# A change to a kernel

A Trainium2 kernel in raw Bass. Each change is traced through the code before it is run; then its result is given, and at the end why.

## The inputs

From the reference program:

~~~python
kernel_name = 'mk_flamingo_gated_d4_seqx_r8_059d29'
~~~

The reference program's inputs, by name, type and shape:

~~~text
x: float32 [16, 128, 128]
ctx_1024: float32 [16, 128, 128]
mask_BxS2_bk0: bool [16, 128]
mask_BxSxS2_ik1: int32 [16, 128, 128]
g_xattn: float32 [4]
g_ffn: float32 [4]
L0_xattn_wq: float32 [128, 128]
L0_xattn_wk: float32 [128, 128]
L0_xattn_wv: float32 [128, 128]
L0_xattn_wo: float32 [128, 128]
L0_ffn_router_w: float32 [8, 128]
L0_ffn_router_b: float32 [8]
L0_ffn_expert_w: float32 [8, 128, 128]
L0_ffn_expert_b: float32 [8, 128]
L1_xattn_Wq: float32 [1024, 128]
L1_xattn_Wk: float32 [1024, 128]
L1_xattn_Wv: float32 [1024, 128]
L1_xattn_Wu: float32 [128, 1024]
L1_xattn_bu: float32 [128]
L1_xattn_qn_w: float32 [64]
L1_xattn_qn_b: float32 [64]
L1_xattn_kn_w: float32 [64]
L1_xattn_kn_b: float32 [64]
L1_ffn_Wr: float32 [128, 8]
L1_ffn_br: float32 [8]
L1_ffn_W_up: float32 [4, 128, 341]
L1_ffn_b_up: float32 [4, 341]
L1_ffn_W_down: float32 [8, 341, 128]
L1_ffn_b_down: float32 [8, 128]
L2_xattn_Wq: float32 [128, 1024]
L2_xattn_Wkv: float32 [128, 2048]
L2_xattn_Wout: float32 [1024, 128]
L2_xattn_b_out: float32 [128]
L2_ffn_gate_w1: float32 [128, 128]
L2_ffn_gate_b1: float32 [128]
L2_ffn_gate_w2: float32 [8, 128]
L2_ffn_gate_b2: float32 [8]
L2_ffn_W1: float32 [512, 128]
L2_ffn_b1: float32 [512]
L2_ffn_W2: float32 [128, 512]
L2_ffn_b2: float32 [128]
L2_ffn_TW1: float32 [8, 512, 128]
L2_ffn_Tb1: float32 [8, 512]
L2_ffn_TW2: float32 [8, 128, 512]
L2_ffn_Tb2: float32 [8, 128]
L3_xattn_gamma: float32 [128]
L3_xattn_beta: float32 [128]
L3_ffn_Wq: float32 [128, 128]
L3_ffn_Wk: float32 [128, 128]
L3_ffn_Wv: float32 [128, 128]
L3_ffn_Wo: float32 [128, 128]
L3_ffn_bo: float32 [128]
L3_ffn_Wr: float32 [128, 8]
L3_ffn_We1: float32 [8, 128, 512]
L3_ffn_be1: float32 [8, 512]
L3_ffn_We2: float32 [8, 512, 128]
L3_ffn_be2: float32 [8, 128]
L3_ffn_ln1_g: float32 [128]
L3_ffn_ln1_b: float32 [128]
L3_ffn_ln2_g: float32 [128]
L3_ffn_ln2_b: float32 [128]
~~~

## The kernel

This version passes the check below. Parts that the changes do not touch are left out, as marked.

~~~python
from contextlib import ExitStack
import numpy as np
import concourse.bass as bass
from concourse import mybir
F32 = mybir.dt.float32
I32 = mybir.dt.int32
U32 = mybir.dt.uint32
U8 = mybir.dt.uint8
BF16 = mybir.dt.bfloat16
ALU = mybir.AluOpType
ACT = mybir.ActivationFunctionType
AX = mybir.AxisListType
B, S, D = 16, 128, 128
H = 16
# ... lines 15 to 17 left out
TOP = 4
LOG_EXP = "natural_log_exp_and_others"
def await_count(engine, semaphore, count):
    engine.wait_ge(semaphore, count)
    if not isinstance(count, int):
        engine.nop(nofuse=True)
class Item:
    def __init__(self, turn, offset, unroll, total):
        self.turn, self.offset, self.unroll = turn, offset, unroll
        self.number = turn * unroll + offset
        self.alive = not isinstance(turn, int) or 0 <= self.number < total
# ... lines 29 to 37 left out
    def slot(self, buffers):
        return self.offset % buffers
    def part(self, parts):
        return self.turn * (self.unroll // parts) + self.offset // parts, self.offset % parts
    def older_than(self, k):
        return not isinstance(self.turn, int) or self.number >= k
def sweep(engine, total, unroll, depth, body):
    head = min(-(-(depth + max(2, unroll)) // unroll) * unroll, total)
    def step(turn, phase):
        body(lambda lag: Item(turn, phase - lag, unroll, total))
    for n in range(head):
        step(n // unroll, n % unroll)
    if total > head:
        with engine.Fori(head // unroll, total // unroll) as turn:
            for phase in range(unroll):
                step(turn, phase)
    for n in range(total, total + depth):
        step(n // unroll, n % unroll)
def col(tensor, index, width=128):
    if isinstance(index, int):
        return tensor[:, index * width:(index + 1) * width]
    return tensor[:, bass.ds(index * width, width)]
class Norm:
    def __init__(self, nc, ctx, name, shared, eps=EPS):
        self.nc, self.k, self.eps = nc, shared, eps
        sem = lambda what: nc.alloc_semaphore(f"{name}_norm_{what}")
        self.updated, self.summed, self.spread = sem("updated"), sem("summed"), sem("spread")
        self.logged, self.rstd_ready = sem("logged"), sem("rstd_ready")
        self.normed, self.turned, self.kept = sem("normed"), sem("turned"), sem("kept")
        self.stats = ctx.enter_context(nc.sbuf_tensor(f"{name}_stats", [128, 2, 8], F32))
# ... lines 68 to 83 left out
        act.activation(v, v, ACT.Ln, bias=self.k.eps5[:, 0:1]).then_inc(self.logged, 1)
        await_count(act, self.logged, n + 1)
        act.activation(v, v, ACT.Exp, scale=-0.5).then_inc(self.rstd_ready, 1)
# ... lines 87 to 93 left out
    def transpose(self, pe, item, out):
        await_count(pe, self.normed, item.number + 1)
        pe.transpose(out, self.xn[:, item.slot(2), :], self.k.ident[:, :]).then_inc(self.turned, 1)
# ... lines 97 to 128 left out
def stage_correlation(nc, k):
    with ExitStack() as ctx:
        sem = lambda what: nc.alloc_semaphore(f"cor_{what}")
# ... lines 132 to 136 left out
        mx, ix = sb("mx", [128, 2, 8]), sb("ix", [128, 2, 8], U32)
        top, idx = sb("top", [128, B * TOP]), sb("idx", [128, B * TOP])
        copied, spectra, spectra_kept = sem("copied"), sem("spectra"), sem("spectra_kept")
        projected, keys_kept, multiplied = sem("projected"), sem("keys_kept"), sem("multiplied")
        inverted, corr_kept = sem("inverted"), sem("corr_kept")
        maxed, indexed, gathered = sem("maxed"), sem("indexed"), sem("gathered")
# ... lines 143 to 245 left out
        chain, exp_ready, shifted = sem("chain"), sem("exp_ready"), sem("shifted")
        with nc.Block(no_gpsimd_drain=True) as block:
            @block.vector
            def _(dve):
# ... lines 250 to 255 left out
                w3 = w[:, :].rearrange("p (b i) -> p b i", i=TOP)
# ... lines 257 to 278 left out
        ct_ready, y_done = sem("ct_ready"), sem("y_done")
# ... lines 280 to 378 left out
def router_logits(nc, k, name, weight, bias):
    with ExitStack() as ctx:
        done, biased = (nc.alloc_semaphore(f"{name}_{what}") for what in ("routed", "biased"))
# ... lines 382 to 396 left out
def router_softmax(nc, k, name):
    with ExitStack() as ctx:
        top = ctx.enter_context(nc.sbuf_tensor(f"{name}_top", [128, B], F32))
        chain, shifted, exped = (nc.alloc_semaphore(f"{name}_{what}")
# ... lines 401 to 418 left out
def gate_biases(nc, k, name, expert_bias):
    with ExitStack() as ctx:
        turned, kept, spread, done = (nc.alloc_semaphore(f"{name}_gates_{what}")
# ... lines 422 to 445 left out
def stage_experts_0(nc, k):
# ... lines 447 to 472 left out
    with ExitStack() as ctx:
        sem = lambda what: nc.alloc_semaphore(f"e0_{what}")
        xs = ctx.enter_context(nc.sbuf_tensor("e0_xs", [128, 2, D], F32))
        staged, experts_done, summed = sem("staged"), sem("experts_done"), sem("summed")
# ... lines 477 to 544 left out
def stage_head_attention(nc, k, name, wq, wk, wv, wo, bias_row, gate, qk_norm=None, key_mask=None):
    W = 64
    G = B * 4
# ... lines 548 to 554 left out
    with ExitStack() as ctx:
        sem = lambda what: nc.alloc_semaphore(f"{name}_{what}")
        sb = lambda what, shape, dt=F32: ctx.enter_context(nc.sbuf_tensor(f"{name}_{what}", shape, dt))
        xs, cs, cv = sb("xs", [128, 2, D]), sb("cs", [128, 2, D]), sb("cv", [128, 2, D])
        qT, kD = sb("qT", [128, 2, 8 * 128]), sb("kD", [128, 2, 8, 2, 128])
        va, oT = sb("va", [128, 2, H, W + 1]), sb("oT", [128, 2, 8 * 128])
        shifted, probs, pT = sb("shifted", [128, 2, 512]), sb("probs", [128, 2, 512]), sb("pT", [128, 2, 512])
        mx, rec, on = sb("mx", [128, 2, 4]), sb("rec", [128, 2, 4]), sb("on", [128, 2, 256])
        if qk_norm is not None:
            sq, ssq, qn = sb("sq", [128, 512]), sb("ssq", [128, 2, 8]), sb("qn", [128, 2, 512])
        staged, v_staged, cleared = sem("staged"), sem("v_staged"), sem("cleared")
# ... lines 566 to 568 left out
        scored, maxed, subtracted, exped = sem("scored"), sem("maxed"), sem("subtracted"), sem("exped")
        p_turned, p_kept = sem("p_turned"), sem("p_kept")
        v_projected, v_kept, weighted = sem("v_projected"), sem("v_kept"), sem("weighted")
        inverted, o_normed, o_turned, o_kept = sem("inverted"), sem("o_normed"), sem("o_turned"), sem("o_kept")
        y_done = sem("y_done")
        norm = Norm(nc, ctx, name, k)
        score_bank, turn_bank = [k.ps[0], k.ps[1]], [k.ps[2], k.ps[3]]
        value_bank, project_bank, qkt_bank, out_bank = k.ps[4], k.ps[5], k.ps[6], k.ps[7]
# ... lines 577 to 593 left out
        def _(pe):
# ... lines 595 to 635 left out
            def scores(i):
# ... lines 637 to 640 left out
                bank = score_bank[i.slot(2)]
# ... lines 642 to 719 left out
        def _(act):
# ... lines 721 to 737 left out
            def keep_qk(i):
                m, (b, g), p = i.number, i.part(4), (i.offset // 4) % 2
                await_count(act, qk_turned if qk_norm is not None else qk_projected, m + 1)
                bank = qkt_bank if qk_norm is not None else project_bank
# ... lines 742 to 752 left out
                for rows, target, source, c in parts:
                    if qk_norm is not None:
                        last = act.activation(target, source, ACT.Identity, scale=qk_norm[rows, c:c + 1],
                                              bias=qk_norm[rows, c + 1:c + 2])
# ... lines 757 to 804 left out
        def _(dve):
# ... lines 806 to 835 left out
            def subtract(i):
# ... lines 837 to 864 left out
def batch_of(item):
    return Item(item.turn, item.offset // 4, item.unroll // 4, B)
def stage_attention_1(nc, k):
    with ExitStack() as ctx:
# ... lines 869 to 872 left out
        def _(dve):
            dve.wait_ge(k.loaded["a1"], 16)
            for j in range(2):
                w3 = k.a1[:, j * 1024:(j + 1) * 1024].rearrange("p (h w) -> p h w", h=H)
# ... lines 877 to 898 left out
def choose_tokens(nc, k):
# ... lines 900 to 902 left out
    with ExitStack() as ctx:
        sem = lambda what: nc.alloc_semaphore(f"choice_{what}")
# ... lines 905 to 983 left out
def expert_quads(nc, k, name, groups, blocks, per_group, up, up_bias, down, function, finish_of, wait_for):
# ... lines 985 to 989 left out
    with ExitStack() as ctx:
        sem = lambda what: nc.alloc_semaphore(f"{name}_{what}")
        hidden = ctx.enter_context(nc.sbuf_tensor(f"{name}_hidden", [128, 2, NB, 512], F32))
        up_done, hidden_ready, down_done, added = (sem("up_done"), sem("hidden_ready"), sem("down_done"),
                                                   sem("added"))
        finish = finish_of(ctx)
        block = ctx.enter_context(nc.Block(no_gpsimd_drain=True))
        UPS = 3 if NB == 3 else 2
        up_bank, down_bank, turn_bank = k.ps[0:UPS], k.ps[3:7], k.ps[7]
# ... lines 999 to 1006 left out
        def _(pe):
            for w in wait_for:
                pe.wait_ge(k.loaded[w], 16)
            def body(at):
                i = at(0)
                if i.alive:
                    m, (q, g) = i.number, i.part(groups)
                    for f, rows in enumerate(blocks):
# ... lines 1015 to 1017 left out
                        bank = up_bank_of(i, f)
# ... lines 1019 to 1034 left out
        def _(act):
            def body(at):
                i = at(0)
                if i.alive:
                    m, (q, g), p = i.number, i.part(groups), i.slot(2)
                    for f, rows in enumerate(blocks):
# ... lines 1041 to 1043 left out
                        act.activation(hidden[0:rows, p, f, :], up_bank_of(i, f)[0:rows, :], function,
                                       bias=up_bias(g, f)).then_inc(hidden_ready, 1)
# ... lines 1046 to 1108 left out
def norm_pass(nc, k, name, moments, keep_tokens):
    with ExitStack() as ctx:
        sem = lambda what: nc.alloc_semaphore(f"{name}_pass_{what}")
        xn = ctx.enter_context(nc.sbuf_tensor(f"{name}_pass_xn", [128, 2, D], F32))
        logged, rstd, normed, turned, kept, copied = (sem(what) for what in (
# ... lines 1114 to 1153 left out
        if keep_tokens:
            @block.gpsimd
            def _(pool):
                def body(at):
# ... lines 1158 to 1160 left out
                    pool.tensor_copy(col(k.XN, n), xn[:, p, :]).then_inc(copied, 1)
                sweep(pool, B, 2, 0, body)
def stage_modulated_mlp(nc, k):
    F, NM, J = 512, E + 1, 8
    R = NM * J
    CHUNKS = 2 * 16
    RING = 4
    with ExitStack() as ctx:
        sem = lambda what: nc.alloc_semaphore(f"mod_{what}")
# ... lines 1170 to 1177 left out
        with nc.Block(no_gpsimd_drain=True) as block:
# ... lines 1179 to 1198 left out
            def _(act):
                for b in range(B):
# ... lines 1201 to 1204 left out
                    act.activation(h[:, 0:128], k.ps[q][:, (b % 4) * 128:(b % 4 + 1) * 128], ACT.Relu,
                                   bias=k.modw[:, 209:210], accum_out=hsum[:, b:b + 1]).then_inc(h_ready, 1)
                act.wait_ge(g_done, 1)
                act.activation(gates[:, :], k.ps[4][0:NM, 0:B], ACT.Identity, scale=1.0 / S,
                               bias=k.modw[0:NM, 210:211]).then_inc(g_kept, 1)
                act.activation(gate_rows[:, :], k.ps[4][0:R, B:2 * B], ACT.Identity, scale=1.0 / S,
                               bias=k.modw[0:R, 211:212]).then_inc(g_kept, 1)
                act.wait_ge(biases_done, 1)
                act.activation(column_bias[:, :], k.ps[5][:, 0:4 * B], ACT.Copy).then_inc(biases_kept, 1)
# ... lines 1214 to 1229 left out
        with nc.Block(no_gpsimd_drain=True) as block:
# ... lines 1231 to 1251 left out
            def _(act):
                def body(at):
# ... lines 1254 to 1258 left out
                    act.activation(mixed[:, slot, :], k.ps[i.slot(2)][:, :], ACT.Copy).then_inc(mix_kept, 1)
# ... lines 1260 to 1265 left out
        stats, moments = sb("stats", [128, 2, 8]), sb("moments", [128, B, 2])
        w1_in, w2_in = [sem(f"w1_in{i}") for i in range(2)], [sem(f"w2_in{i}") for i in range(2)]
        u_done, u_ready, y_done = sem("u_done"), sem("u_ready"), sem("y_done")
        updated, summed, spread, noted = sem("updated"), sem("summed"), sem("spread"), sem("noted")
        with nc.Block(no_gpsimd_drain=True) as block:
            @block.sync
            def _(sp):
                def body(at):
# ... lines 1274 to 1278 left out
                    if b.older_than(2):
                        await_count(sp, y_done, n - 1)
# ... lines 1281 to 1283 left out
            def _(pe):
                def body(at):
# ... lines 1286 to 1297 left out
                    if b.alive:
# ... lines 1299 to 1309 left out
                        last.then_inc(y_done, 1)
                sweep(pe, B, 2, 1, body)
            @block.scalar
            def _(act):
                def body(at):
# ... lines 1315 to 1317 left out
                    if b.older_than(2):
                        await_count(act, y_done, n - 1)
                    for f in range(4):
                        c = f * B + n
                        bias = column_bias[:, c:c + 1] if isinstance(c, int) else column_bias[:, bass.ds(c, 1)]
                        act.activation(u[:, p, f * 128:(f + 1) * 128], k.ps[p][:, f * 128:(f + 1) * 128],
                                       ACT.Gelu_apprx_tanh, bias=bias).then_inc(u_ready, 1)
                sweep(act, B, 2, 0, body)
            @block.vector
            def _(dve):
                def body(at):
# ... lines 1329 to 1331 left out
                    await_count(dve, y_done, n + 1)
                    dve.scalar_tensor_tensor(out=x, in0=k.ps[2 + p][:, 0:128], scalar=k.tg[:, 6:7], in1=x,
                                             op0=ALU.mult, op1=ALU.add).then_inc(updated, 1)
# ... lines 1335 to 1337 left out
                    dve.bn_stats(stats[:, p, 0:6], x).then_inc(summed, 1)
                    await_count(dve, summed, n + 1)
                    dve.bn_aggr(stats[:, p, 6:8], stats[:, p, 0:6]).then_inc(spread, 1)
                    await_count(dve, spread, n + 1)
                    dve.tensor_copy(col(moments[:, :, :].rearrange("p b m -> p (b m)"), n, 2),
                                    stats[:, p, 6:8]).then_inc(noted, 1)
# ... lines 1344 to 1352 left out
def stage_masked_attention(nc, k):
    NEG = -9e15
    with ExitStack() as ctx:
        sem = lambda what: nc.alloc_semaphore(f"single_{what}")
        sb = lambda what, shape, dt=F32: ctx.enter_context(nc.sbuf_tensor(f"single_{what}", shape, dt))
        hidden_key, open_key, fill = sb("hidden_key", [128, 512]), sb("open_key", [128, 2, 512]), sb("fill", [128, 2, 512])
        logits, probs, pT = sb("logits", [128, 2, 512]), sb("probs", [128, 2, 512]), sb("pT", [128, 2, 512])
        mx, rec = sb("mx", [128, 2, 4]), sb("rec", [128, 2, 4])
        o, stats = sb("o", [128, 2, 512]), sb("stats", [128, 6])
        spread, moments = sb("spread", [128, 2, 4, 2]), sb("moments", [128, B, 2])
        marked, opened = sem("marked"), sem("opened")
        scored, chain, shifted, exped = sem("scored"), sem("chain"), sem("shifted"), sem("exped")
        turned, kept, weighted, varied, logged, rstd = (sem(w) for w in ("turned", "kept", "weighted", "varied",
                                                                         "logged", "rstd"))
        with nc.Block(no_gpsimd_drain=True) as block:
            @block.gpsimd
            def _(pool):
                pool.wait_ge(k.loaded["mask_ik1"], 16)
                for q in range(4):
                    if q:
                        pool.wait_ge(opened, 2 * q)
                    if q >= 2:
                        pool.wait_ge(shifted, q - 1)
# ... lines 1376 to 1379 left out
                    pool.tensor_scalar(open_key[:, q % 2, :], hidden_key[:, :], -1.0, 1.0, ALU.mult,
                                       ALU.add).then_inc(opened, 1)
            @block.tensor
            def _(pe):
                for q in range(4):
                    for j in range(4):
                        b = 4 * q + j
                        last = pe.matmul(k.ps[q][:, j * 128:(j + 1) * 128], k.XNT[:, b * 128:(b + 1) * 128],
                                         k.ctxT[:, b * 128:(b + 1) * 128], start=True, stop=True)
                    last.then_inc(scored, 1)
                for q in range(4):
                    pe.wait_ge(exped, q + 1)
                    if q >= 2:
                        pe.wait_ge(kept, q - 1)
                    for j in range(4):
                        last = pe.transpose(k.ps[4 + q % 2][:, j * 128:(j + 1) * 128],
                                            probs[:, q % 2, j * 128:(j + 1) * 128], k.ident)
# ... lines 1397 to 1404 left out
                    last.then_inc(weighted, 1)
            @block.scalar
            def _(act):
                act.preload_act_table_set(LOG_EXP)
                for q in range(4):
                    act.wait_ge(shifted, q + 1)
                    if q >= 2:
                        act.wait_ge(turned, q - 1)
                    act.activation(probs[:, q % 2, :], logits[:, q % 2, :], ACT.Exp).then_inc(exped, 1)
                    act.wait_ge(turned, q + 1)
                    if q >= 2:
                        act.wait_ge(weighted, q - 1)
                    act.activation(pT[:, q % 2, :], k.ps[4 + q % 2][:, :], ACT.Copy).then_inc(kept, 1)
                    act.wait_ge(varied, q + 1)
                    v = spread[:, q % 2, :, 1]
                    act.activation(v, v, ACT.Ln, bias=k.eps5[:, 0:1]).then_inc(logged, 1)
                    act.wait_ge(logged, q + 1)
                    act.activation(v, v, ACT.Exp, scale=-0.5).then_inc(rstd, 1)
            @block.vector
            def _(dve):
# ... lines 1425 to 1433 left out
                def softmax_rows(q):
# ... lines 1435 to 1437 left out
                    if q >= 2:
                        dve.wait_ge(exped, q - 1)
                    link(dve.scalar_tensor_tensor(out=l, in0=k.ps[q][:, :], scalar=float(D) ** -0.5,
                                                  in1=open_key[:, p, :], op0=ALU.mult, op1=ALU.mult))
                    link(dve.tensor_tensor(l, l, fill[:, p, :], ALU.add))
                    link(dve.tensor_reduce(mx[:, p, :], four(l), AX.X, ALU.max))
                    dve.tensor_tensor(four(l), four(l), wide(mx[:, p, :]), ALU.subtract).then_inc(shifted, 1)
                def output(q):
                    p = q % 2
                    dve.wait_ge(exped, q + 1)
                    link(dve.tensor_reduce(rec[:, p, :], four(probs[:, p, :]), AX.X, ALU.add))
                    link(dve.reciprocal(rec[:, p, :], rec[:, p, :]))
                    dve.wait_ge(weighted, q + 1)
                    link(dve.tensor_tensor(four(o[:, p, :]), four(k.ps[6 + p][:, :]), wide(rec[:, p, :]), ALU.mult))
                    for j in range(4):
                        link(dve.bn_stats(stats[:, :], o[:, p, j * 128:(j + 1) * 128]))
                        last = dve.bn_aggr(spread[:, p, j, :], stats[:, :])
# ... lines 1455 to 1457 left out
                def add(q):
                    p, x = q % 2, k.X[:, q * 512:(q + 1) * 512]
                    s = spread[:, p, :, :]
                    t = o[:, p, :]
                    dve.wait_ge(rstd, q + 1)
                    dve.wait_ge(varied, q + 1)
                    link(dve.tensor_tensor(four(t), four(t), wide(s[:, :, 0]), ALU.subtract))
                    link(dve.tensor_tensor(four(t), four(t), wide(s[:, :, 1]), ALU.mult))
                    link(dve.tensor_tensor(four(t), four(t), k.affine3(0).unsqueeze(1).to_broadcast([128, 4, D]),
                                           ALU.mult))
                    link(dve.tensor_tensor(four(t), four(t), k.affine3(1).unsqueeze(1).to_broadcast([128, 4, D]),
                                           ALU.add))
                    link(dve.scalar_tensor_tensor(out=x, in0=t, scalar=k.tg[:, 3:4], in1=x, op0=ALU.mult, op1=ALU.add))
                    for j in range(4):
                        link(dve.bn_stats(stats[:, :], k.X[:, q * 512 + j * 128:q * 512 + (j + 1) * 128]))
                        link(dve.bn_aggr(moments[:, 4 * q + j, :], stats[:, :]))
                dve.wait_ge(k.loaded["affine3"], 16)
                softmax_rows(0)
                softmax_rows(1)
                for q in range(4):
                    output(q)
                    if q + 2 < 4:
                        softmax_rows(q + 2)
                    if q:
                        add(q - 1)
                add(3)
# ... lines 1484 to 1490 stand in the diff
        xs, qT, kT = sb("xs", [128, 2, D]), sb("qT", [128, 2, S]), sb("kT", [128, 2, S])
        kD, va = sb("kD", [128, 2, H, S]), sb("va", [128, 2, H, W + 1])
        shifted, probs, pT = sb("shifted", [128, 2, 512]), sb("probs", [128, 2, 512]), sb("pT", [128, 2, 512])
        mx, rec = sb("mx", [128, 2, 4]), sb("rec", [128, H])
        on, oT = sb("on", [128, D]), sb("oT", [128, D])
        r1, stats, out = sb("r1", [128, D]), sb("stats", [128, 8]), sb("out", [128, 2, D])
        staged, cleared = sem("staged"), sem("cleared")
        projected, qkv_kept, k_spread = sem("projected"), sem("qkv_kept"), sem("k_spread")
        scored, maxed, subtracted, exped = sem("scored"), sem("maxed"), sem("subtracted"), sem("exped")
        p_turned, p_kept, weighted, inverted = sem("p_turned"), sem("p_kept"), sem("weighted"), sem("inverted")
        o_normed, o_turned, o_kept, y_done = sem("o_normed"), sem("o_turned"), sem("o_kept"), sem("y_done")
        added, summed, spread, logged, rstd = (sem(w) for w in ("added", "summed", "spread", "logged", "rstd"))
        chain, out_ready, out_turned, out_kept = sem("chain"), sem("out_ready"), sem("out_turned"), sem("out_kept")
        score_bank, turn_bank, value_bank = k.ps[0:2], k.ps[2:4], k.ps[4:6]
        project_bank, side_bank = k.ps[6], k.ps[7]
        block = ctx.enter_context(nc.Block(no_gpsimd_drain=True))
        @block.gpsimd
        def _(pool):
            pool.memset(va[:, :, :, W:W + 1], 1.0).then_inc(cleared, 1)
            def body(at):
                i = at(PROJECT)
                if i.alive and i.offset % 4 == 0:
                    b = batch_of(i)
                    if b.older_than(2):
                        await_count(pool, projected, b.number - 1)
                    pool.tensor_copy(xs[:, b.slot(2), :], col(k.XNT, b.number)).then_inc(staged, 1)
                i = at(BLOCKS)
                if i.alive:
                    (b, g), p = i.part(4), (i.offset // 4) % 2
                    await_count(pool, qkv_kept, b + 1)
                    if i.older_than(8):
                        await_count(pool, scored, i.number - 7)
# ... lines 1523 to 1534 stand in the diff
                    await_count(pe, k_spread, m + 1)
                    if i.older_than(2):
                        await_count(pe, subtracted, m - 1)
# ... lines 1538 to 1553 stand in the diff
                    await_count(pe, p_kept, m + 1)
                    if g == 0 and i.older_than(8):
                        await_count(pe, o_normed, b - 1)
                    for j in range(4):
                        h = 4 * g + j
                        last = pe.matmul(value_bank[p][:, h * (W + 1):(h + 1) * (W + 1)],
# ... lines 1560 to 1583 stand in the diff
                    await_count(pe, o_kept, b.number + 1)
# ... lines 1585 to 1608 stand in the diff
                    await_count(act, projected, n + 1)
                    if b.older_than(2):
                        await_count(act, scored, 4 * n - 4)
                        await_count(act, k_spread, 4 * n - 4)
                        await_count(act, weighted, 4 * n - 4)
                    elif n == 0:
                        act.wait_ge(cleared, 1)
                    act.activation(qT[:, p, :], project_bank[:, 0:128], ACT.Copy)
# ... lines 1617 to 1622 stand in the diff
                    await_count(act, p_turned, m + 1)
# ... lines 1624 to 1644 stand in the diff
                i = at(SCORE)
                if i.alive:
                    m, p = i.number, i.slot(2)
# ... lines 1648 to 1680 stand in the diff
                    n, p = b.number, b.slot(2)
                    await_count(dve, rstd, n + 1)
                    dve.tensor_scalar(r1[:, :], r1[:, :], stats[:, 6:7], stats[:, 7:8], ALU.subtract,
                                      ALU.mult).then_inc(chain, 1)
                    await_count(dve, chain, 3 * n + 1)
                    dve.tensor_tensor(r1[:, :], r1[:, :], k.affine3(2), ALU.mult).then_inc(chain, 1)
                    await_count(dve, chain, 3 * n + 2)
                    if b.older_than(2):
                        await_count(dve, out_turned, n - 1)
# ... lines 1690 to 1701 stand in the diff
        best, first = sb("best", [128, 2, B]), sb("first", [128, B])
        hot, rest = sb("hot", [128, 2, B, E]), sb("rest", [128, B, E])
        weight = sb("weight", [128, 2, B])
        chain, shifted, exped = (nc.alloc_semaphore(f"two_{w}") for w in ("chain", "shifted", "exped"))
        block = ctx.enter_context(nc.Block(no_gpsimd_drain=True))
        wide = [128, B, E]
        @block.vector
        def _(dve):
            links = [0]
            def link(instruction):
                links[0] += 1
                instruction.then_inc(chain, 1)
                dve.wait_ge(chain, links[0])
            def pick(n, source):
                link(dve.tensor_reduce(best[:, n, :], source, AX.X, ALU.max))
                link(dve.tensor_tensor(hot[:, n], source, best[:, n, :].unsqueeze(2).to_broadcast(wide), ALU.is_equal))
                link(dve.tensor_tensor(hot[:, n], hot[:, n], k.down8.unsqueeze(1).to_broadcast(wide), ALU.mult))
                link(dve.tensor_reduce(first[:, :], hot[:, n], AX.X, ALU.max))
                link(dve.tensor_tensor(hot[:, n], k.down8.unsqueeze(1).to_broadcast(wide),
                                       first[:, :].unsqueeze(2).to_broadcast(wide), ALU.is_equal))
            pick(0, k.logits[:, :, :])
            link(dve.scalar_tensor_tensor(out=rest[:, :, :], in0=hot[:, 0], scalar=-2.0, in1=k.logits[:, :, :],
                                          op0=ALU.mult, op1=ALU.add))
            pick(1, rest[:, :, :])
            link(dve.tensor_tensor(weight[:, 0, :], best[:, 0, :], best[:, 0, :], ALU.subtract))
            dve.tensor_tensor(weight[:, 1, :], best[:, 1, :], best[:, 0, :], ALU.subtract).then_inc(shifted, 1)
            dve.wait_ge(exped, 1)
            link(dve.tensor_tensor(first[:, :], weight[:, 0, :], weight[:, 1, :], ALU.add))
            link(dve.reciprocal(first[:, :], first[:, :]))
# ... lines 1731 to 1733 left out
            dve.tensor_tensor(k.gate[:, :, :], hot[:, 0], hot[:, 1], ALU.add)
        @block.scalar
        def _(act):
            act.wait_ge(shifted, 1)
            act.activation(weight[:, :, :], weight[:, :, :], ACT.Exp).then_inc(exped, 1)
class SumFinish:
    depth = 0
    def __init__(self, nc, ctx, k, moments):
        self.k, self.moments = k, moments
        sem = lambda what: nc.alloc_semaphore(f"last_{what}")
        self.joined, self.summed, self.spread, self.noted = sem("joined"), sem("summed"), sem("spread"), sem("noted")
        self.stats = ctx.enter_context(nc.sbuf_tensor("last_stats", [128, 8], F32))
    def tensor(self, pe, batch, bank):
# ... lines 1747 to 1749 left out
    def vector(self, dve, batch, bank, added, per_quad):
# ... lines 1751 to 1754 left out
        total = col(self.k.XN, n)
        await_count(dve, added, q * per_quad + per_quad)
        dve.tensor_tensor(total, total, col(self.k.out1, n), ALU.add).then_inc(self.joined, 1)
# ... lines 1758 to 1760 left out
        dve.bn_stats(self.stats[:, 0:6], total).then_inc(self.summed, 1)
        await_count(dve, self.summed, n + 1)
        dve.bn_aggr(self.stats[:, 6:8], self.stats[:, 0:6]).then_inc(self.spread, 1)
        await_count(dve, self.spread, n + 1)
        dve.tensor_copy(col(self.moments[:, :, :].rearrange("p b m -> p (b m)"), n, 2),
                        self.stats[:, 6:8]).then_inc(self.noted, 1)
def stage_experts_3(nc, k):
# ... lines 1768 to 1772 left out
    with ExitStack() as ctx:
        moments = ctx.enter_context(nc.sbuf_tensor("last_moments", [128, B, 2], F32))
# ... lines 1775 to 1780 left out
        chain, logged, rstd = (nc.alloc_semaphore(f"final_{w}") for w in ("chain", "logged", "rstd"))
        stored = nc.alloc_semaphore("stored")
        ready = nc.alloc_semaphore("output_ready")
        with nc.Block(no_gpsimd_drain=True) as block:
            @block.scalar
            def _(act):
                act.preload_act_table_set(LOG_EXP)
                v = moments[:, :, 1]
                act.activation(v, v, ACT.Ln, bias=k.eps5[:, 1:2]).then_inc(logged, 1)
                act.wait_ge(logged, 1)
                act.activation(v, v, ACT.Exp, scale=-0.5).then_inc(rstd, 1)
            @block.vector
            def _(dve):
                dve.wait_ge(rstd, 1)
# ... lines 1795 to 1799 left out
                for q in range(4):
                    cut = slice(q * 512, (q + 1) * 512)
                    t, x = k.XN[:, cut].rearrange("p (b d) -> p b d", b=4), k.X[:, cut]
                    wide = [128, 4, D]
                    mv = moments[:, 4 * q:4 * q + 4, :]
                    link(dve.tensor_tensor(t, t, mv[:, :, 0].unsqueeze(2).to_broadcast(wide), ALU.subtract))
                    link(dve.tensor_tensor(t, t, mv[:, :, 1].unsqueeze(2).to_broadcast(wide), ALU.mult))
                    link(dve.tensor_tensor(t, t, k.affine3(4).unsqueeze(1).to_broadcast(wide), ALU.mult))
                    link(dve.tensor_tensor(t, t, k.affine3(5).unsqueeze(1).to_broadcast(wide), ALU.add))
                    dve.scalar_tensor_tensor(out=x, in0=k.XN[:, cut], scalar=k.tg[:, 7:8], in1=x, op0=ALU.mult,
                                             op1=ALU.add).then_inc(ready, 1)
# ... lines 1811 to 1819 left out
def flamingo_layers(nc, dram, out):
    k = Shared()
    with ExitStack() as ctx:
        def sb(name, shape, dt=F32):
            return ctx.enter_context(nc.sbuf_tensor(name, shape, dt))
        def sem(name):
            return nc.alloc_semaphore(name)
        k.ps = [ctx.enter_context(nc.psum_tensor(f"bank{i}", [128, BANK], F32)) for i in range(8)]
        k.X, k.XN, k.XNT = sb("X", [128, B * D]), sb("XN", [128, B * D]), sb("XNT", [128, B * D])
# ... lines 1829 to 1831 left out
        k.ident, k.hmask, k.iota8, k.cmod = consts[:, 0:128], consts[:, 128:144], consts[:, 144:152], consts[:, 152:153]
        k.ones, k.before, k.jmask = consts[:, 153:281], consts[:, 281:409], consts[:, 409:417]
        dft = sb("dft", [128, 5 * 128])
        k.cas2, k.cs2, k.icas = dft[:, 0:256], dft[:, 256:512], dft[:, 512:640]
        k.gates, k.tg, k.eps5 = sb("gates", [128, 8]), sb("tg", [128, 8]), sb("eps5", [128, 2])
# ... lines 1837 to 1839 left out
        k.bias, k.small = sb("bias", [1, 256]), sb("small", [128, dram["small"].shape[1]])
# ... lines 1841 to 1849 left out
        k.w3, k.bias3 = sb("w3", [128, 512]), sb("bias3", [1, 128])
# ... lines 1851 to 1869 left out
        for first, last in SEMAPHORE_GROUPS:
# ... lines 1871 to 1968 left out
~~~

## The check

Each version is built for the chip and then run in the instruction-level simulator with its race detector on. The run must end, and the outputs must be finite and agree with the reference within bounds. A version can fail by a data race, a semaphore race, a deadlock, NaN or inf, wrong values, a read of memory that it has not written, or a refusal by the build. The simulator fills memory that was never written with NaN and refuses most reads of bytes that still belong to an earlier tile.

## Change 1, to the kernel above

~~~diff
--- before.py
+++ after.py
@@ -1484,7 +1484,8 @@
         norm_pass(nc, k, "single", moments, keep_tokens=True)
 def stage_block_attention(nc, k):
     G, W = B * 4, 8
-    PROJECT, BLOCKS, SCORE, TURN_P, VALUES, NORM_O, TURN_O, OUT, ADD, NORMALISE, KEEP = 0, 1, 2, 3, 4, 5, 6, 7, 8, 9, 10
+    PROJECT, KEEP_QKV, BLOCKS, SCORE, EXP, TURN_P, VALUES, NORM_O, TURN_O, OUT, ADD, NORMALISE, KEEP, TURN_OUT = \
+        0, 1, 4, 3, 5, 5, 6, 6, 7, 7, 7, 8, 9, 10
     with ExitStack() as ctx:
         sem = lambda what: nc.alloc_semaphore(f"blk_{what}")
         sb = lambda what, shape, dt=F32: ctx.enter_context(nc.sbuf_tensor(f"blk_{what}", shape, dt))
@@ -1523,12 +1524,28 @@
                     pool.tensor_tensor(kD[:, p, 4 * g:4 * g + 4, :], kT[:, p, :].unsqueeze(1).to_broadcast([128, 4, S]),
                                        k.hmask[:, 4 * g:4 * g + 4].unsqueeze(2).to_broadcast([128, 4, S]),
                                        ALU.mult).then_inc(k_spread, 1)
-            sweep(pool, G, 8, KEEP, body)
+            sweep(pool, G, 8, TURN_OUT, body)
         @block.tensor
         def _(pe):
             for w in ("w3", "bias3", "small3"):
                 pe.wait_ge(k.loaded[w], 16)
             def body(at):
+                i = at(TURN_OUT)
+                if i.alive and i.offset % 4 == 3:
+                    b = batch_of(i)
+                    await_count(pe, out_ready, b.number + 1)
+                    pe.transpose(side_bank[:, 256:384], out[:, b.slot(2), :], k.ident).then_inc(out_turned, 1)
+                i = at(PROJECT)
+                if i.alive and i.offset % 4 == 0:
+                    b = batch_of(i)
+                    n, p = b.number, b.slot(2)
+                    await_count(pe, staged, n + 1)
+                    if b.older_than(1):
+                        await_count(pe, qkv_kept, n)
+                    pe.matmul(project_bank[:, 0:128], k.w3[:, 0:128], xs[:, p, :], start=True, stop=True)
+                    pe.matmul(project_bank[:, 128:256], k.w3[:, 128:256], xs[:, p, :], start=True, stop=True)
+                    pe.matmul(project_bank[:, 256:384], xs[:, p, :], k.w3[:, 256:384], start=True,
+                              stop=True).then_inc(projected, 1)
                 i = at(SCORE)
                 if i.alive:
                     m, (b, g), p = i.number, i.part(4), (i.offset // 4) % 2
@@ -1538,16 +1555,13 @@
                     pe.matmul(score_bank[i.slot(2)][:, :], qT[:, p, :],
                               kD[:, p, 4 * g:4 * g + 4, :].rearrange("p h s -> p (h s)"), start=True,
                               stop=True).then_inc(scored, 1)
-                i = at(TURN_P)
-                if i.alive:
-                    m, p = i.number, i.slot(2)
-                    await_count(pe, exped, m + 1)
-                    if i.older_than(2):
-                        await_count(pe, p_kept, m - 1)
-                    for j in range(4):
-                        last = pe.transpose(turn_bank[p][:, j * 128:(j + 1) * 128],
-                                            probs[:, p, j * 128:(j + 1) * 128], k.ident)
-                    last.then_inc(p_turned, 1)
+                i = at(TURN_O)
+                if i.alive and i.offset % 4 == 3:
+                    b = batch_of(i)
+                    await_count(pe, o_normed, b.number + 1)
+                    if b.older_than(1):
+                        await_count(pe, out_kept, b.number)
+                    pe.transpose(side_bank[:, 0:128], on[:, :], k.ident).then_inc(o_turned, 1)
                 i = at(VALUES)
                 if i.alive:
                     m, (b, g), p = i.number, i.part(4), (i.offset // 4) % 2
@@ -1560,24 +1574,16 @@
                                          pT[:, i.slot(2), j * 128:(j + 1) * 128], va[:, p, h, :],
                                          start=True, stop=True)
                     last.then_inc(weighted, 1)
-                i = at(PROJECT)
-                if i.alive and i.offset % 4 == 0:
-                    b = batch_of(i)
-                    n, p = b.number, b.slot(2)
-                    await_count(pe, staged, n + 1)
-                    if b.older_than(1):
-                        await_count(pe, qkv_kept, n)
-                    pe.matmul(project_bank[:, 0:128], k.w3[:, 0:128], xs[:, p, :], start=True, stop=True)
-                    pe.matmul(project_bank[:, 128:256], k.w3[:, 128:256], xs[:, p, :], start=True, stop=True)
-                    pe.matmul(project_bank[:, 256:384], xs[:, p, :], k.w3[:, 256:384], start=True,
-                              stop=True).then_inc(projected, 1)
-                i = at(TURN_O)
-                if i.alive and i.offset % 4 == 3:
-                    b = batch_of(i)
-                    await_count(pe, o_normed, b.number + 1)
-                    if b.older_than(1):
-                        await_count(pe, out_kept, b.number)
-                    pe.transpose(side_bank[:, 0:128], on[:, :], k.ident).then_inc(o_turned, 1)
+                i = at(TURN_P)
+                if i.alive:
+                    m, p = i.number, i.slot(2)
+                    await_count(pe, exped, m + 1)
+                    if i.older_than(2):
+                        await_count(pe, p_kept, m - 1)
+                    for j in range(4):
+                        last = pe.transpose(turn_bank[p][:, j * 128:(j + 1) * 128],
+                                            probs[:, p, j * 128:(j + 1) * 128], k.ident)
+                    last.then_inc(p_turned, 1)
                 i = at(OUT)
                 if i.alive and i.offset % 4 == 3:
                     b = batch_of(i)
@@ -1585,24 +1591,19 @@
                     pe.matmul(side_bank[:, 128:256], k.ones[0:1, :], k.bias3[0:1, :], start=True, stop=False)
                     pe.matmul(side_bank[:, 128:256], oT[:, :], k.w3[:, 384:512], start=False,
                               stop=True).then_inc(y_done, 1)
-                i = at(NORMALISE)
-                if i.alive and i.offset % 4 == 3:
-                    b = batch_of(i)
-                    await_count(pe, out_ready, b.number + 1)
-                    pe.transpose(side_bank[:, 256:384], out[:, b.slot(2), :], k.ident).then_inc(out_turned, 1)
-            sweep(pe, G, 8, KEEP, body)
+            sweep(pe, G, 8, TURN_OUT, body)
         @block.scalar
         def _(act):
             act.preload_act_table_set(LOG_EXP)
             def body(at):
-                i = at(SCORE)
+                i = at(EXP)
                 if i.alive:
                     m, p = i.number, i.slot(2)
                     await_count(act, subtracted, m + 1)
                     if i.older_than(2):
                         await_count(act, p_turned, m - 1)
                     act.activation(probs[:, p, :], shifted[:, p, :], ACT.Exp, scale=W ** -0.5).then_inc(exped, 1)
-                i = at(PROJECT)
+                i = at(KEEP_QKV)
                 if i.alive and i.offset % 4 == 0:
                     b = batch_of(i)
                     n, p = b.number, b.slot(2)
@@ -1617,6 +1618,20 @@
                     act.activation(kT[:, p, :], project_bank[:, 128:256], ACT.Copy)
                     act.activation(va[:, p, :, 0:W], project_bank[:, 256:384].rearrange("p (h w) -> p h w", w=W),
                                    ACT.Copy).then_inc(qkv_kept, 1)
+                i = at(NORMALISE)
+                if i.alive and i.offset % 4 == 3:
+                    b, v = batch_of(i), stats[:, 7:8]
+                    await_count(act, spread, b.number + 1)
+                    act.activation(v, v, ACT.Ln, bias=k.eps5[:, 1:2]).then_inc(logged, 1)
+                    await_count(act, logged, b.number + 1)
+                    act.activation(v, v, ACT.Exp, scale=-0.5).then_inc(rstd, 1)
+                i = at(TURN_O)
+                if i.alive and i.offset % 4 == 3:
+                    b = batch_of(i)
+                    await_count(act, o_turned, b.number + 1)
+                    if b.older_than(1):
+                        await_count(act, y_done, b.number)
+                    act.activation(oT[:, :], side_bank[:, 0:128], ACT.Copy).then_inc(o_kept, 1)
                 i = at(TURN_P)
                 if i.alive:
                     m, p = i.number, i.slot(2)
@@ -1624,21 +1639,7 @@
                     if i.older_than(2):
                         await_count(act, weighted, m - 1)
                     act.activation(pT[:, p, :], turn_bank[p][:, :], ACT.Copy).then_inc(p_kept, 1)
-                i = at(TURN_O)
-                if i.alive and i.offset % 4 == 3:
-                    b = batch_of(i)
-                    await_count(act, o_turned, b.number + 1)
-                    if b.older_than(1):
-                        await_count(act, y_done, b.number)
-                    act.activation(oT[:, :], side_bank[:, 0:128], ACT.Copy).then_inc(o_kept, 1)
-                i = at(ADD)
-                if i.alive and i.offset % 4 == 3:
-                    b, v = batch_of(i), stats[:, 7:8]
-                    await_count(act, spread, b.number + 1)
-                    act.activation(v, v, ACT.Ln, bias=k.eps5[:, 1:2]).then_inc(logged, 1)
-                    await_count(act, logged, b.number + 1)
-                    act.activation(v, v, ACT.Exp, scale=-0.5).then_inc(rstd, 1)
-            sweep(act, G, 8, KEEP, body)
+            sweep(act, G, 8, TURN_OUT, body)
         @block.vector
         def _(dve):
             def body(at):
@@ -1648,33 +1649,11 @@
                     bank = score_bank[p][:, :].rearrange("p (h s) -> p h s", h=4)
                     await_count(dve, scored, m + 1)
                     dve.tensor_reduce(mx[:, p, :], bank, AX.X, ALU.max).then_inc(maxed, 1)
-                    await_count(dve, maxed, m + 1)
-                    if i.older_than(2):
-                        await_count(dve, exped, m - 1)
-                    dve.tensor_tensor(shifted[:, p, :].rearrange("p (h s) -> p h s", h=4), bank,
-                                      mx[:, p, :].unsqueeze(2).to_broadcast([128, 4, S]),
-                                      ALU.subtract).then_inc(subtracted, 1)
-                i = at(NORM_O)
-                if i.alive and i.offset % 4 == 3:
-                    b = batch_of(i)
-                    n = b.number
-                    o = value_bank[b.slot(2)][:, 0:H * (W + 1)].rearrange("p (h w) -> p h w", h=H)
-                    await_count(dve, weighted, 4 * n + 4)
-                    dve.reciprocal(rec[:, :], o[:, :, W:W + 1].rearrange("p h w -> p (h w)")).then_inc(inverted, 1)
-                    await_count(dve, inverted, n + 1)
-                    if b.older_than(1):
-                        await_count(dve, o_turned, n)
-                    dve.tensor_tensor(on[:, :].rearrange("p (h w) -> p h w", h=H), o[:, :, 0:W],
-                                      rec[:, :].unsqueeze(2).to_broadcast([128, H, W]), ALU.mult).then_inc(o_normed, 1)
-                i = at(ADD)
+                i = at(KEEP)
                 if i.alive and i.offset % 4 == 3:
                     n = batch_of(i).number
-                    await_count(dve, y_done, n + 1)
-                    dve.tensor_tensor(r1[:, :], side_bank[:, 128:256], col(k.XN, n), ALU.add).then_inc(added, 1)
-                    await_count(dve, added, n + 1)
-                    dve.bn_stats(stats[:, 0:6], r1[:, :]).then_inc(summed, 1)
-                    await_count(dve, summed, n + 1)
-                    dve.bn_aggr(stats[:, 6:8], stats[:, 0:6]).then_inc(spread, 1)
+                    await_count(dve, out_turned, n + 1)
+                    dve.tensor_scalar(col(k.XNT, n), side_bank[:, 256:384], 1.0, None, ALU.mult).then_inc(out_kept, 1)
                 i = at(NORMALISE)
                 if i.alive and i.offset % 4 == 3:
                     b = batch_of(i)
@@ -1690,12 +1669,37 @@
                     dve.tensor_tensor(out[:, p, :], r1[:, :], k.affine3(3), ALU.add).then_inc(out_ready, 1)
                     await_count(dve, out_ready, n + 1)
                     dve.tensor_scalar(col(k.out1, n), out[:, p, :], 1.0, None, ALU.mult).then_inc(chain, 1)
-                i = at(KEEP)
+                i = at(NORM_O)
+                if i.alive and i.offset % 4 == 3:
+                    b = batch_of(i)
+                    n = b.number
+                    o = value_bank[b.slot(2)][:, 0:H * (W + 1)].rearrange("p (h w) -> p h w", h=H)
+                    await_count(dve, weighted, 4 * n + 4)
+                    dve.reciprocal(rec[:, :], o[:, :, W:W + 1].rearrange("p h w -> p (h w)")).then_inc(inverted, 1)
+                    await_count(dve, inverted, n + 1)
+                    if b.older_than(1):
+                        await_count(dve, o_turned, n)
+                    dve.tensor_tensor(on[:, :].rearrange("p (h w) -> p h w", h=H), o[:, :, 0:W],
+                                      rec[:, :].unsqueeze(2).to_broadcast([128, H, W]), ALU.mult).then_inc(o_normed, 1)
+                i = at(SCORE)
+                if i.alive:
+                    m, p = i.number, i.slot(2)
+                    await_count(dve, maxed, m + 1)
+                    if i.older_than(2):
+                        await_count(dve, exped, m - 1)
+                    dve.tensor_tensor(shifted[:, p, :].rearrange("p (h s) -> p h s", h=4), score_bank[p][:, :].rearrange("p (h s) -> p h s", h=4),
+                                      mx[:, p, :].unsqueeze(2).to_broadcast([128, 4, S]),
+                                      ALU.subtract).then_inc(subtracted, 1)
+                i = at(ADD)
                 if i.alive and i.offset % 4 == 3:
                     n = batch_of(i).number
-                    await_count(dve, out_turned, n + 1)
-                    dve.tensor_scalar(col(k.XNT, n), side_bank[:, 256:384], 1.0, None, ALU.mult).then_inc(out_kept, 1)
-            sweep(dve, G, 8, KEEP, body)
+                    await_count(dve, y_done, n + 1)
+                    dve.tensor_tensor(r1[:, :], side_bank[:, 128:256], col(k.XN, n), ALU.add).then_inc(added, 1)
+                    await_count(dve, added, n + 1)
+                    dve.bn_stats(stats[:, 0:6], r1[:, :]).then_inc(summed, 1)
+                    await_count(dve, summed, n + 1)
+                    dve.bn_aggr(stats[:, 6:8], stats[:, 0:6]).then_inc(spread, 1)
+            sweep(dve, G, 8, TURN_OUT, body)
 def choose_two(nc, k):
     with ExitStack() as ctx:
         sb = lambda what, shape: ctx.enter_context(nc.sbuf_tensor(f"two_{what}", shape, F32))
~~~

### Trace

1. Hunks in order.
- The lag constants become PROJECT 0, KEEP_QKV 1, SCORE 3, BLOCKS 4, EXP 5, TURN_P 5, VALUES 6, NORM_O 6, TURN_O 7, OUT 7, ADD 7, NORMALISE 8, KEEP 9, TURN_OUT 10. That is fourteen names for fourteen values.
- All sweeps take depth TURN_OUT.
- On PE, the `out` transpose moves to the front at lag 10, then PROJECT, SCORE, TURN_O, VALUES, TURN_P, OUT.
- On ACT the order is EXP, KEEP_QKV, NORMALISE (Ln/Exp on `stats[:, 7:8]`), TURN_O, TURN_P.
- On DVE the order is SCORE max, KEEP, NORMALISE, NORM_O, SCORE subtract, ADD.
- The buffers, banks and semaphore names are unchanged. No wait is deleted; each moves with its block.

2. Sweep limits. G = 64, unroll = 8, depth = 10. `head` is ceil((10+8)/8)*8 = 24, the same as with the old KEEP = 10. In the loop (turns 3 to 7) the smallest item is 24-10 = 14, batch 3. All thresholds (`older_than(8)`, `older_than(2)`, `older_than(1)`) are truly met there, so returning True for a register turn is right. The tail runs n = 64..73, and item 63 reaches TURN_OUT at n = 73. Offsets go down to -10, and Python's `//` and `%` give floors: offset -9 has part 3 of the batch two turn-halves lower, and slots stay 0 or 1. Counts and indices agree.

3. Can SCORE at lag 3 precede BLOCKS at lag 4? PE at step s runs SCORE(s-3) and waits `k_spread, m + 1`, which Pool raises in its own step s+1. Pool needs `qkv_kept, b + 1` for batch b, and `scored, i.number - 7`, meaning score m-8 (PE step m-5). At Pool step 4b the xs copy needs only `projected, b.number - 1`, batch b-2. Nothing there comes from PE step s or later, so Pool may run one step ahead.

4. KEEP_QKV(b) on ACT stands in step 4b+1. It waits `projected, n + 1` (PE step 4b), `scored, 4 * n - 4` (score 4b-5, PE step 4b-2), `k_spread, 4 * n - 4` (Pool step 4b-1) and `weighted, 4 * n - 4` (VALUES(4b-5), PE step 4b+1, the same step). Does PE reach it? In step 4b+1 PE first does TURN_OUT of item 4b-9, needing `out_ready` from DVE step 4b-1. Then SCORE(4b-2) needs kD of batch b-1, whose projection ACT kept at step 4b-3, and subtract(4b-4) from DVE step 4b-1. VALUES(4b-5) then needs `p_kept` from ACT step 4b. With b = 2: ACT step 9 waits four `weighted`; VALUES(3) is in PE step 9 and needs p_kept(3) from ACT step 8. No return to ACT step 9 appears.

5. KEEP at lag 9 waits `out_turned, n + 1`, raised by a transpose at lag 10. DVE step t = item+9 (t mod 4 = 0) waits for the first instruction group of PE step t+1. PE must therefore finish step t.
- SCORE(t-3) needs subtract up to t-5, DVE step t-2.
- VALUES(t-6) needs p_kept from ACT step t-1. That ACT step holds NORMALISE(t-9), needing `spread` from ADD in DVE step t-2.
- TURN_P(t-5) needs `exped` from ACT step t, which needs subtract(t-5), again DVE step t-2.
- TURN_O and OUT are absent, since t-7 is 1 mod 4.
- TURN_OUT(t-9) needs `out_ready` from NORMALISE in DVE step t-1.

First real trip: item 3, DVE step 12, PE step 13. Last: item 63, DVE step 72, PE step 73. This suspicion resolves by the counts, without a cycle.

6. The other DVE waits. NORM_O at step t (1 mod 4) needs VALUES(t-6) in PE step t, before which PE needs only subtract t-5. ADD at step t (2 mod 4) needs `y_done`, OUT in PE step t. OUT needs `o_kept` from ACT step t, where TURN_O precedes TURN_P and follows EXP(t-5). PE TURN_O in that step needs `o_normed` from DVE t-1 and `out_kept` of the previous batch from DVE t-2. For item 7: PE step 14, o_normed = 2 from DVE step 13, out_kept = 1 from DVE step 12. NORMALISE at t waits `rstd` from ACT step t, and `spread` for it was raised in DVE step t-1. No wait points forward into a loop.

7. The split max and subtract. `mx[:, p, :]` is written, then KEEP, NORMALISE and NORM_O may intervene before subtract reads it. `await_count(dve, maxed, m + 1)` moved with the subtract, which matters because the Trainium skill's VectorE page says its drain does not make a same-engine read-after-write safe. Can PE overwrite the score bank in the gap? SCORE(m+2) waits `subtracted, m - 1` in its own numbering, so subtract(m) has finished. That count also protects `mx` slot p from max(m+2). The name `p` is rebound by other blocks, but `m, p = i.number, i.slot(2)` is reassigned and the bank expression is written out in full.

8. The shared `side_bank` (bank 7): can PE write while ACT or DVE reads another column range? The Trainium skill's PSUM page makes different columns of one bank and quadrant collide as well. The chain per batch is: TURN_O, ACT copy (`o_turned`), OUT (`o_kept`), DVE ADD (`y_done`), then NORMALISE through `added`, `summed`, `spread`, `rstd`, `chain`, then TURN_OUT (`out_ready`), KEEP (`out_turned`), and the next TURN_O by `out_kept, b.number`. Every handoff is a semaphore on the producer. On PE, TURN_OUT(b-1) is step 4b+9 and TURN_O(b) is 4b+10, so the program order matches the chain. The bank never has two users.

9. The remaining banks. PROJECT waits `qkv_kept, n` before rewriting bank 6. `turn_bank` waits `p_kept, m - 1`, and `value_bank[p]` waits `o_normed, b - 1`, which means batch b-2 was read. Matmul groups sharing bank 6 are each single start/stop writes to disjoint columns, and the bias pair in OUT stays adjacent, so no start clears an open group.

10. SBUF reuse.
- `probs` waits `p_turned, m - 1`, `shifted` waits `exped, m - 1`, and `pT` waits `weighted, m - 1`.
- `on` waits `o_turned, n`, `oT` waits `y_done, b.number`, and `out` waits `out_turned, n - 1`.
- `r1` and `stats` have one copy: NORMALISE(b) is DVE step 4b+11 and ADD(b+1) is 4b+14, and the `chain` waits and `out_ready` finish the reads first.
- `qT`, `kT` and `va` are guarded by the three waits of step 4.
- `XNT` column n is rewritten in KEEP, long after Pool's `staged` copy fed that batch.

The first writes of `va` follow `cleared`.

11. Operands. The moved instructions are textually the same, the engines are the same, and GpSimd still touches no PSUM. Values keep the same arithmetic.

12. Weighing: no fault was found. The riskiest change is KEEP at lag 9 waiting on the lag-10 transpose, with bank 7 shared; it is closed by TURN_OUT standing first in PE's body and by `await_count(pe, out_kept, b.number)`. The version is forecast to pass, with a small remaining chance of an overlooked deadlock.

Verdict before the run: it passes the check (chance of passing: 90 in 100).

### Result

The version passed the check.

## Why change 1 passed

A near version deadlocked:

~~~text
DeadlockException: Deadlock detected!
simulate(): machine quiescent with 26 timeline(s) still parked — deadlock:
  Core 0: PE waits for ACT, ACT waits for PE.
  The program has branches, so an instruction said to be still to come may never run.
  Core 0: PE is stuck at I-10858 (Matmult, kernel.py:1573): blk_p_kept (Sem154) is 3 and must be >= 4. ACT 
~~~

From that version to this one:

~~~diff
--- before.py
+++ after.py
@@ -1485,6 +1485,6 @@
 def stage_block_attention(nc, k):
     G, W = B * 4, 8
-    PROJECT, BLOCKS, SCORE, EXP, TURN_P, VALUES, NORM_O, TURN_O, OUT, ADD, NORMALISE, KEEP, TURN_OUT = \
-        0, 4, 3, 5, 5, 6, 6, 7, 7, 7, 8, 9, 10
+    PROJECT, KEEP_QKV, BLOCKS, SCORE, EXP, TURN_P, VALUES, NORM_O, TURN_O, OUT, ADD, NORMALISE, KEEP, TURN_OUT = \
+        0, 1, 4, 3, 5, 5, 6, 6, 7, 7, 7, 8, 9, 10
     with ExitStack() as ctx:
         sem = lambda what: nc.alloc_semaphore(f"blk_{what}")
@@ -1604,5 +1604,5 @@
                         await_count(act, p_turned, m - 1)
                     act.activation(probs[:, p, :], shifted[:, p, :], ACT.Exp, scale=W ** -0.5).then_inc(exped, 1)
-                i = at(PROJECT)
+                i = at(KEEP_QKV)
                 if i.alive and i.offset % 4 == 0:
                     b = batch_of(i)
~~~

The deciding point is ACT keeping q, k and v. For batch n it waits `await_count(act, weighted, 4 * n - 4)`, while VALUES waits `await_count(pe, p_kept, m + 1)`, and ACT raises `p_kept` in its TURN_P block, later in the same body.

In the near version the keep ran under `at(PROJECT)`, lag 0. At n = 2 it stands in ACT step 8 and needs `weighted` at 4, which VALUES of item 3 supplies in PE step 9. That VALUES needs `p_kept` at 4, from TURN_P of item 3, which also falls in ACT step 8 but behind the keep. The message shows this: `blk_p_kept` "is 3 and must be >= 4". The count ACT waits for is cut off; `weighted` is the likely one.

`KEEP_QKV` = 1 moves the keep to ACT step 9, after TURN_P(3) has finished step 8, so PE can go on. The old lags were safe because VALUES had lag 4: item 3 was weighted in PE step 7, before ACT step 8.

The rule comes from the code: each engine runs its queue in order, so a wait must not depend on an increment placed behind it on the same engine.

On a chip. No chip run of this version is shown, and a pass in the simulator leaves that open.

The trace in hindsight. The forecast was right. Step 4 decided it: with b = 2 it set ACT step 9 against `weighted` from PE step 9 and `p_kept` from ACT step 8, exactly the link that the near version broke.

False details, none decisive:
- Step 2, "two turn-halves lower": -9 // 4 is -3, so three.
- Step 6, "PE needs only subtract t-5": for t = 1 mod 4, PE also needs `out_ready` (DVE step t-2), `k_spread` and `p_kept` (ACT step t-1).
- Step 11, "textually the same": the subtract now writes out `score_bank[p]` instead of `bank`.

Step 5 left out PROJECT in PE step t, whose `qkv_kept` comes from ACT step t-3. Step 12 ranked KEEP riskiest; the near failure points to `KEEP_QKV`. The pass settles the deadlock doubts.

To carry over. When pipeline lags are changed in a software-pipelined sweep, recompute for each wait the step and the position in the body of its producer, and follow that producer's own waits back to the waiting engine: an increment placed behind the wait on that engine is a deadlock.
